# A change to a kernel

A Trainium2 kernel in raw Bass. Each change is traced through the code before it is run; then its result is given, and at the end why.

## The reference

~~~python
import numpy as np
import jax
import jax.numpy as jnp
def _softmax(x, axis=-1):
    return jax.nn.softmax(x, axis=axis)
def _gelu(x):
    return jax.nn.gelu(x, approximate=True)
def _silu(x):
    return jax.nn.silu(x)
def _sigmoid(x):
    return jax.nn.sigmoid(x)
def _layernorm(x, axis=-1, eps=1e-05):
    m = jnp.mean(x, axis=axis, keepdims=True)
    v = jnp.var(x, axis=axis, keepdims=True)
    return (x - m) / jnp.sqrt(v + eps)
def _scatter_add(tgt, idx, src, axis=0):
    return tgt.at[idx].add(src)
def _segment_sum(src, seg, n):
    return jax.ops.segment_sum(src, seg, n)
kernel_name = 'mk_seq_preln_d1_jaxref_r8_2949f0'
def setup_inputs(seed: int=0):
    np.random.seed(seed)
    _w = jnp.asarray
    def _L0_attn_setup():
        import jax, jax.numpy as jnp
        import numpy as np
        N_HEAD = 16
        key = jax.random.key(seed)
        k1, k2, k3 = jax.random.split(key, 3)
        B, T, C = (2, 256, 256)
        x = jax.random.normal(k1, (B, T, C), dtype=jnp.float32)
        w_attn = jax.random.normal(k2, (C, 3 * C), dtype=jnp.float32) * (1.0 / np.sqrt(C))
        w_proj = jax.random.normal(k3, (C, C), dtype=jnp.float32) * (1.0 / np.sqrt(C))
        return {'x': x, 'w_attn': w_attn, 'w_proj': w_proj}
    _L0_attn_in = _L0_attn_setup()
    def _L0_ffn_setup():
        import jax, jax.numpy as jnp
        import numpy as np
        B, S, D = (2, 256, 256)
        E, I, TOPK = (64, 96, 8)
        M = B * S
        CAP = 2 * (M * TOPK) // E
        def _moe(x, router_weight, gate_proj, up_proj, down_proj):
            b, s, d = x.shape
            xf = x.reshape(-1, d)
            m = xf.shape[0]
            logits = xf @ router_weight
            probs = jax.nn.softmax(logits.astype(jnp.float32), axis=-1)
            topw, topi = jax.lax.top_k(probs, TOPK)
            topw = topw / topw.sum(axis=-1, keepdims=True)
            flat_e = topi.reshape(-1)
            flat_w = topw.reshape(-1).astype(x.dtype)
            order = jnp.argsort(flat_e)
            se = flat_e[order]
            tok = order // TOPK
            counts = jax.ops.segment_sum(jnp.ones_like(flat_e), flat_e, num_segments=E)
            starts = jnp.cumsum(counts) - counts
            pos = jnp.arange(m * TOPK) - starts[se]
            valid = pos < CAP
            posc = jnp.minimum(pos, CAP - 1)
            xe = jnp.zeros((E, CAP, d), x.dtype).at[se, pos].set(xf[tok], mode='drop')
            h = jax.nn.silu(jnp.einsum('ecd,edi->eci', xe, gate_proj)) * jnp.einsum('ecd,edi->eci', xe, up_proj)
            ye = jnp.einsum('eci,eid->ecd', h, down_proj)
            contrib = jnp.where(valid[:, None], ye[se, posc], 0.0) * flat_w[order][:, None]
            out = jnp.zeros((m, d), x.dtype).at[tok].add(contrib)
            return out.reshape(b, s, d)
        key = jax.random.key(seed)
        k0, k1, k2, k3, k4 = jax.random.split(key, 5)
        return {'x': jax.random.normal(k0, (B, S, D), jnp.float32), 'router_weight': jax.random.normal(k1, (D, E), jnp.float32) * 0.02, 'gate_proj': jax.random.normal(k2, (E, D, I), jnp.float32) * 0.02, 'up_proj': jax.random.normal(k3, (E, D, I), jnp.float32) * 0.02, 'down_proj': jax.random.normal(k4, (E, I, D), jnp.float32) * 0.02}
    _L0_ffn_in = _L0_ffn_setup()
    _d = {'L0_attn_x': _L0_attn_in['x'], 'L0_attn_w_attn': _L0_attn_in['w_attn'], 'L0_attn_w_proj': _L0_attn_in['w_proj'], 'L0_ffn_router_weight': _L0_ffn_in['router_weight'], 'L0_ffn_gate_proj': _L0_ffn_in['gate_proj'], 'L0_ffn_up_proj': _L0_ffn_in['up_proj'], 'L0_ffn_down_proj': _L0_ffn_in['down_proj']}
    _x0 = _d['L0_attn_x']
    _d['L0_attn_x'] = jax.random.normal(jax.random.fold_in(jax.random.key(seed), 1), (8, 512, 256), dtype=_x0.dtype)
    del _x0
    return _d
def reference(L0_attn_x, L0_attn_w_attn, L0_attn_w_proj, L0_ffn_router_weight, L0_ffn_gate_proj, L0_ffn_up_proj, L0_ffn_down_proj):
    def _L0_attn_ref(x, w_attn, w_proj):
        import jax, jax.numpy as jnp
        import numpy as np
        N_HEAD = 16
        B, T, C = x.shape
        H = N_HEAD
        D = C // H
        qkv = x @ w_attn
        q, k, v = jnp.split(qkv, 3, axis=-1)
        q = q.reshape(B, T, H, D).transpose(0, 2, 1, 3)
        k = k.reshape(B, T, H, D).transpose(0, 2, 1, 3)
        v = v.reshape(B, T, H, D).transpose(0, 2, 1, 3)
        scale = 1.0 / np.sqrt(D).astype(np.float32)
        att = jnp.einsum('bhqd,bhkd->bhqk', q, k) * scale
        causal = jnp.tril(jnp.ones((T, T), dtype=bool))
        att = jnp.where(causal[None, None, :, :], att, jnp.float32(-jnp.inf))
        att = jax.nn.softmax(att, axis=-1)
        y = jnp.einsum('bhqk,bhkd->bhqd', att, v)
        y = y.transpose(0, 2, 1, 3).reshape(B, T, C)
        return y @ w_proj
    def _L0_ffn_ref(x, router_weight, gate_proj, up_proj, down_proj):
        import jax, jax.numpy as jnp
        import numpy as np
        B, S, D = (2, 256, 256)
        E, I, TOPK = (64, 96, 8)
        M = B * S
        CAP = 2 * (M * TOPK) // E
        def _moe(x, router_weight, gate_proj, up_proj, down_proj):
            b, s, d = x.shape
            xf = x.reshape(-1, d)
            m = xf.shape[0]
            logits = xf @ router_weight
            probs = jax.nn.softmax(logits.astype(jnp.float32), axis=-1)
            topw, topi = jax.lax.top_k(probs, TOPK)
            topw = topw / topw.sum(axis=-1, keepdims=True)
            flat_e = topi.reshape(-1)
            flat_w = topw.reshape(-1).astype(x.dtype)
            order = jnp.argsort(flat_e)
            se = flat_e[order]
            tok = order // TOPK
            counts = jax.ops.segment_sum(jnp.ones_like(flat_e), flat_e, num_segments=E)
            starts = jnp.cumsum(counts) - counts
            pos = jnp.arange(m * TOPK) - starts[se]
            valid = pos < CAP
            posc = jnp.minimum(pos, CAP - 1)
            xe = jnp.zeros((E, CAP, d), x.dtype).at[se, pos].set(xf[tok], mode='drop')
            h = jax.nn.silu(jnp.einsum('ecd,edi->eci', xe, gate_proj)) * jnp.einsum('ecd,edi->eci', xe, up_proj)
            ye = jnp.einsum('eci,eid->ecd', h, down_proj)
            contrib = jnp.where(valid[:, None], ye[se, posc], 0.0) * flat_w[order][:, None]
            out = jnp.zeros((m, d), x.dtype).at[tok].add(contrib)
            return out.reshape(b, s, d)
        return _moe(x, router_weight, gate_proj, up_proj, down_proj)
    x = L0_attn_x
    x = x + _L0_attn_ref(_layernorm(x, axis=-1), L0_attn_w_attn, L0_attn_w_proj)
    x = x + _L0_ffn_ref(_layernorm(x, axis=-1), L0_ffn_router_weight, L0_ffn_gate_proj, L0_ffn_up_proj, L0_ffn_down_proj)
    return x
_drawn_inputs = setup_inputs
def setup_inputs(seed=0):
    import zlib
    import numpy as np
    out = dict(_drawn_inputs(seed))
    spreads = {}
    factors = {'L0_ffn_router_weight': 8.0,
     'L0_ffn_gate_proj': 8.0,
     'L0_ffn_up_proj': 8.0,
     'L0_ffn_down_proj': 8.0}
    for name, (base, spread) in spreads.items():
        noise = np.random.default_rng([zlib.crc32(name.encode()), seed]).standard_normal(out[name].shape)
        drawn = base * np.exp(spread * noise) if base else spread * noise
        out[name] = jnp.asarray(drawn.astype(out[name].dtype))
    for name, factor in factors.items():
        out[name] = (out[name] * factor).astype(out[name].dtype)
    return out
~~~

## The kernel

This version passes the check below. Parts that the changes do not touch are left out, as marked.

~~~python
from contextlib import ExitStack
import concourse.bass as bass
from concourse import mybir
ALU = mybir.AluOpType
ACT = mybir.ActivationFunctionType
AX = mybir.AxisListType
F32 = mybir.dt.float32
BF16 = mybir.dt.bfloat16
I32 = mybir.dt.int32
U32 = mybir.dt.uint32
P = 128
B = 8
T = 512
C = 256
H = 16
D = 16
E = 64
I = 96
TOPK = 8
CAP = 128
N = B * T
TT = T // P
CC = C // P
GH = 4
NG = H // GH
ROWW = C + E
EPS = 1e-5
SCALE = 0.25
NEG = -1e30
QPART = (0, 0, 0, 1, 1, 2)
KPART = (0, 1, 2, 0, 1, 0)
KROWS = D * len(QPART)
MROWS = KROWS + 3
PAIRS = H // 2
LAG = PAIRS // 2
FILLS = (((0, 3, 0),), ((0, 2, 0), (0, 0, 384)), ((1, 3, 0),), ((1, 2, 0), (1, 0, 384)), ((0, 1, 0), (1, 1, 256)))
FP = len(FILLS)
NF = FP * PAIRS
MAXIMA = 4 * H
MBANKS = 3
ST_AT = {0: 0, 1: 512, 3: 896, 2: 1024}
PW = 1280
KB_OF_PART = ((0, 3), (1, 2))
def due(eng, sem, per, b, k, apart=None):
    if isinstance(b, int):
        if per * b + k > 0:
            eng.wait_ge(sem, per * b + k)
        return
    eng.wait_ge(sem, b * per + k)
    if apart is not None:
        eng.sem_inc(apart, 1)
def before(n):
    return n - MBANKS if n >= MBANKS else max(m for m in range(NF) if m % MBANKS == n) - NF
def maxima_by(n):
    pair, f = divmod(n, len(FILLS))
    return 8 * pair + sum(len(x) for x in FILLS[:f + 1])
def attention(nc, x, w_attn, w_proj, w_router, parts_d, acc0, acc1, table_d, maskT_d):
    x_v = x.rearrange("b (t p) c -> b p t c", p=P)
    acc0_v = acc0[0:N, :].rearrange("(b t p) c -> b p t c", t=TT, p=P)
    table_v = table_d.rearrange("(b t p) c -> b p t c", t=TT, p=P)
    with ExitStack() as ctx:
        def sb(name, shape, dt=F32):
            return ctx.enter_context(nc.sbuf_tensor(name, shape, dt))
        def sem(name):
            return ctx.enter_context(nc.semaphore(name))
# ... lines 66 to 81 left out
        rstd1 = sb("rstd1", [P, TT])
# ... lines 83 to 102 left out
        rstd2 = sb("rstd2", [P, TT])
        row = sb("row", [P, TT, ROWW])
# ... lines 105 to 112 left out
        wsum = sb("wsum", [P, TT])
        winv = sb("winv", [P, TT])
        chosenT = sb("chosenT", [P, T], BF16)
        ps_max = [ctx.enter_context(nc.psum_tensor(f"ps_max{n}", [P, T], F32)) for n in range(MBANKS)]
        ps_exp = [ctx.enter_context(nc.psum_tensor(f"ps_exp{n}", [P, T], F32)) for n in range(2)]
        ps_pv = ctx.enter_context(nc.psum_tensor("ps_pv", [P, T], F32))
        ps_jobs = [ctx.enter_context(nc.psum_tensor(f"ps_job{n}", [P, T], F32)) for n in range(2)]
        s_w = sem("weights_in")
        s_passed = sem("passed")
        s_zero = sem("zeros_ready")
        s_const = sem("consts_ready")
# ... lines 124 to 175 left out
        s_top = sem("topk_steps")
        s_ex = sem("router_exp_ready")
        s_rowst = sem("table_stored")
        s_ch_mm = sem("chosenT_in_psum")
        s_ch = sem("chosenT_ready")
        s_chst = sem("chosenT_stored")
        JOBS = [
            (0, 0, "yT", 0, -2), (0, 2, "yT", 1, -2), (0, 4, "npT", 3, -1),
            (1, 0, "proj", 0, -2), (1, 2, "proj", 1, -2), (1, 3, "xnT", 0, 1), (1, 4, "xnT", 1, 1),
# ... lines 185 to 191 left out
        ACT_AT = {
# ... lines 193 to 203 left out
            (7, 1): [("v", 1, 1)], (7, 4): [("ch", 0, -2)],
        }
        DVE_AT = {
            (0, 0): [("stat1", 0, 1), ("stat1", 1, 1)], (0, 1): [("stat1", 2, 1), ("stat1", 3, 1)],
            (0, 2): [("aggr1", 0, 1), ("neg0", 3, -1), ("neg1", 3, -1)],
            (0, 3): [("neg2", 3, -1), ("neg3", 3, -1)],
            (1, 0): [("shift1", 0, 1)], (1, 1): [("proj", 0, -2)], (1, 3): [("proj", 1, -2)],
            (2, 0): [("neg0", 0, 0), ("neg1", 0, 0)], (2, 1): [("neg2", 0, 0), ("neg3", 0, 0)],
            (2, 2): [("qk", 0, 1)], (2, 3): [("stat2", 0, -2), ("stat2", 1, -2)],
            (2, 4): [("stat2", 2, -2), ("stat2", 3, -2)],
            (3, 0): [("qk", 1, 1)], (3, 1): [("aggr2", 0, -2)], (3, 2): [("qk", 2, 1)], (3, 3): [("shift2", 0, -2)],
            (4, 0): [("qk", 3, 1), ("neg0", 1, 0)], (4, 1): [("neg1", 1, 0), ("neg2", 1, 0), ("neg3", 1, 0)],
            (5, 3): [("top8", 0, -2)], (5, 4): [("cut", 0, -2)],
            (6, 0): [("neg0", 2, 0), ("neg1", 2, 0)], (6, 1): [("neg2", 2, 0), ("neg3", 2, 0)],
            (6, 2): [("choose", 0, -2)], (6, 4): [("o", 0, -1)],
            (7, 0): [("o", 1, -1)], (7, 1): [("w0", 0, -2), ("w1", 0, -2)], (7, 2): [("o", 2, -1), ("w2", 0, -2)],
            (7, 3): [("o", 3, -1), ("w3", 0, -2)],
        }
        POOL_AT = {
            (0, 3): [("rstd1", 0, 1)], (3, 0): [("part3", 0, 1)], (3, 2): [("rstd2", 0, -2), ("part3", 1, 1)],
            (4, 0): [("part3", 2, 1)], (4, 2): [("part3", 3, 1)],
        }
        TAKEN = {"xnT": (s_xnT, 2), "qk": (s_rest, 4), "v": (s_v, 2), "npT": (s_npT, 4), "o": (s_y, 4),
                 "yT": (s_yT, 2), "proj": (s_x2, 2), "x2T": (s_x2T, 2), "lg": (s_lg, 1), "ch": (s_ch, 1)}
        BANK = {(name, k): n % 2 for n, (_, _, name, k, _) in enumerate(JOBS)}
        def there(rep, off):
            return 0 <= rep + off < B
        def expo(i, rep, p):
            if p < LAG:
                return (i - 1, (rep - 1) % 2, 2 * (p + LAG)) if there(rep, -1) else None
            return (i, rep % 2, 2 * (p - LAG)) if there(rep, 0) else None
        def walk(eng, body):
            for i in range(-1, 3):
                body(i, i)
            with eng.Fori(3, B - 2, 2) as i:
                body(i, 3)
                body(i + 1, 4)
            for i in range(B - 1, B + 2):
                body(i, i)
        block = ctx.enter_context(nc.Block())
        @block.sync
        def _(sp):
            def body(i, rep):
                on = lambda off: 0 <= rep + off < B
                def negmax_rows(b, par, g):
                    due(sp, s_npT, NG, b, g + 1)
                    for n in range(3):
                        sp.dma_start(Qs[par][KROWS + n:KROWS + n + 1, GH * g:GH * g + GH, :],
                                     npT[GH * n:GH * n + GH, :]).then_inc(s_nrow[g], 16)
                if on(1):
                    due(sp, s_xn, TT, i, TT)
                    sp.dma_start(xa[:, :, :], x_v[i + 1]).then_inc(s_xa, 16)
                if on(-1):
                    negmax_rows(i - 1, (rep - 1) % 2, 3)
                if on(-2):
                    due(sp, s_x2, 2, i - 3, 2)
                    sp.dma_start(xb[:, :, :], x_v[i - 2]).then_inc(s_xb, 16)
                if on(-2):
                    due(sp, s_x2, 2, i - 2, 2)
                    sp.dma_start(acc0_v[i - 2], x2[:, :, :]).then_inc(s_x2st, 16)
                if on(0):
                    negmax_rows(i, rep % 2, 0)
                if on(1):
                    due(sp, s_p3, 4, i + 1, 4)
                    for n in range(3):
                        sp.dma_start(parts_d[i + 1, n].rearrange("(g p) t -> p g t", p=P),
                                     part[n][:, :, :]).then_inc(s_pst, 16)
                if on(0):
                    negmax_rows(i, rep % 2, 1)
                if on(1):
                    due(sp, s_pst, 48, i + 1, 48, apart=s_passed)
                    par = (rep + 1) % 2
                    for half in range(2):
                        if on(-1) and half == 0:
                            due(sp, s_sT, NF, i - 1, NF)
                        if on(0) and half == 1:
                            due(sp, s_s, NF, i, NF // 2 + 1)
                        h0 = half * H // 2
                        for st, off, which in ((Ks, C, KPART), (Qs, 0, QPART)):
                            for n, m in enumerate(which):
                                src = parts_d[i + 1, m, off:off + C, :].rearrange("(h d) t -> d h t", d=D)
                                sp.dma_start(st[par][D * n:D * n + D, h0:h0 + H // 2, :],
                                             src[:, h0:h0 + H // 2, :]).then_inc(s_stk[half], 16)
                if on(0):
                    negmax_rows(i, rep % 2, 2)
                if isinstance(i, int) and i == 0:
                    sp.wait_ge(s_zero, 1)
                    sp.dma_start(acc0[N:N + P, :], zeros[:, :]).then_inc(s_acc, 16)
                    sp.dma_start(acc1.rearrange("(t p) c -> p t c", p=P),
                                 zeros[:, :].unsqueeze(1).to_broadcast([P, N // P + 1, C])).then_inc(s_acc, 16)
                if on(-2):
                    due(sp, s_top, 15, i - 2, 15)
                    sp.dma_start(table_v[i - 2], row[:, :, :]).then_inc(s_rowst, 16)
                    due(sp, s_ch, 1, i - 2, 1)
                    sp.dma_start(maskT_d[i - 2], chosenT[:, :]).then_inc(s_chst, 16)
            walk(sp, body)
            sp.wait_ge(s_acc, 32)
            sp.wait_ge(s_x2st, 16 * B)
            sp.wait_ge(s_rowst, 16 * B)
            sp.wait_ge(s_chst, 16 * B)
        @block.gpsimd
        def _(pool):
            pool.memset(zeros[:, :], 0.0).then_inc(s_zero, 1)
            for m in (ident, identb, causal):
                pool.memset(m[:, :], 0.0).then_inc(s_id0, 1)
            pool.memset(minus_half[:, :], -0.5).then_inc(s_const, 1)
            pool.wait_ge(s_id0, 3)
            for m in (ident, identb):
                pool.affine_select(out=m[:, :], in_=m[:, :], compare_op=ALU.not_equal, fill=1.0, base=0,
                                   pattern=[[-1, P]], channel_multiplier=1).then_inc(s_const, 1)
            diag = causal[:, T - P:T]
            pool.affine_select(out=diag, in_=diag, compare_op=ALU.is_ge, fill=NEG, base=0,
                               pattern=[[-1, P]], channel_multiplier=1).then_inc(s_const, 1)
            for v in Va:
                pool.memset(v[:, :, :, D:2 * D], 1.0).then_inc(s_vones, 1)
            pool.wait_ge(s_const, 4)
            def rstd(s_mv, s_ve, s_rs, mv, ve, out, b):
                due(pool, s_mv, TT, b, TT, apart=s_passed)
                pool.tensor_scalar(ve[:, :], mv[:, :, 1], EPS, None, ALU.add).then_inc(s_ve, 1)
                due(pool, s_ve, 1, b, 1)
                pool.tensor_tensor(out[:, :], ve[:, :], minus_half[:, 0:TT], ALU.pow).then_inc(s_rs, 1)
            def body(i, rep):
                for p in range(PAIRS):
                    for f in range(FP):
                        if (e := expo(i, rep, p)) is not None:
                            b, _, h0 = e
                            n = FP * (h0 // 2) + f
                            if f == FP - 1:
                                at = h0 % (2 * GH)
                                diag, blocks = pT[:, at:at + 2, ST_AT[2]:ST_AT[2] + P], 2
                            else:
                                v = pT[:, (h0 + f // 2) % (2 * GH), :].rearrange("p (a n) -> p a n", n=P)
                                diag, blocks = (v[:, 0:1, :], 1) if f % 2 == 0 else (v[:, 4:8:3, :], 2)
                            due(pool, s_exp, NF, b, n + 1, apart=s_passed)
                            pool.affine_select(out=diag, in_=diag, compare_op=ALU.is_ge, fill=0.0, base=0,
                                               pattern=[[0, blocks], [1, P]], channel_multiplier=-1)\
                                .then_inc(s_msk, 1)
                        for name, k, off in POOL_AT.get((p, f), ()):
                            if not there(rep, off):
                                continue
                            b = i + off
                            if name == "rstd1":
                                due(pool, s_xn, TT, b, 0)
                                rstd(s_mv1, s_ve1, s_rs1, mv1, ve1, rstd1, b)
                            if name == "rstd2":
                                due(pool, s_row, TT, b, 0)
                                rstd(s_mv2, s_ve2, s_rs2, mv2, ve2, rstd2, b)
                            if name == "part3":
                                due(pool, s_pst, 48, b, 0)
                                due(pool, s_p2, 4, b, k + 1)
                                pool.tensor_tensor(part[2][:, k, :], rest[:, k % 2, :], part[1][:, k, :],
                                                   ALU.subtract).then_inc(s_p3, 1)
            walk(pool, body)
        @block.scalar
        def _(act):
# ... lines 359 to 366 left out
            def take(name, k, b, par):
# ... lines 368 to 419 left out
                    due(act, s_x2T_mm, 2, b, k + 1)
                    act.activation(xn2T[:, k, :], ps_job[:, :], ACT.Copy).then_inc(s_x2T, 1)
                if name == "ch":
                    due(act, s_chst, 16, b, 0)
                    due(act, s_ch_mm, 1, b, 1)
                    act.activation(chosenT[:, :], job_b[:, 0:T], ACT.Copy).then_inc(s_ch, 1)
            def body(i, rep):
                for p in range(PAIRS):
                    for f in range(FP):
                        if (e := expo(i, rep, p)) is not None:
                            b, _, h0 = e
                            n = FP * (h0 // 2) + f
                            if f == 0:
                                due(act, s_pv, NG, b, h0 // GH - 1)
                            due(act, s_sT, NF, b, n + 1)
                            at = (h0 + f // 2) % (2 * GH)
                            if f == FP - 1:
                                at = h0 % (2 * GH)
                                dst = pT[:, at:at + 2, ST_AT[2]:PW]
                                src = ps_exp[n % 2][:, :].rearrange("p (h n) -> p h n", h=2)
                            else:
                                c = T * (f % 2)
                                dst, src = pT[:, at, c:c + T], ps_exp[n % 2][:, :]
                            act.activation(dst, src, ACT.Exp, scale=SCALE).then_inc(s_exp, 1)
                        for name, k, off in ACT_AT.get((p, f), ()):
                            if there(rep, off):
                                take(name, k, i + off, (rep + off) % 2)
            walk(act, body)
        @block.tensor
        def _(pe):
            pe.wait_ge(s_const, 4)
            pe.wait_ge(s_w, 48)
            pe.wait_ge(s_ones, 2)
            pe.wait_ge(s_vones, 2)
# ... lines 454 to 514 left out
            def body(i, rep):
                last = {BANK[j[2], j[3]]: (j, i - 1) for j in JOBS if there(rep - 1, j[4])}
                for p in range(PAIRS):
                    for f in range(FP):
                        if there(rep, 0):
                            if f == 0 and p % (PAIRS // 2) == 0:
                                due(pe, s_stk[p // (PAIRS // 2)], 192, i, 192)
                            max_fill(i, rep % 2, p, f)
                        if (e := expo(i, rep, p)) is not None:
                            exp_fill(*e, f)
                        for j in JOBS:
                            _, _, name, k, off = j
                            if j[0:2] != (p, f) or not there(rep, off):
                                continue
                            bank = BANK[name, k]
                            if bank in last:
                                (_, _, lname, lk, loff), li = last[bank]
                                taken, per = TAKEN[lname]
                                due(pe, taken, per, li + loff, lk + 1)
                            job(name, k, i + off)
                            last[bank] = (j, i)
                        if f in (1, 3):
                            off = 0 if p >= 6 else -1
                            if there(rep, off):
                                g = (p + 2) // 2 % NG
                                value_part(i + off, (rep + off) % 2, g, p % 2, f // 2)
# ... lines 541 to 576 left out
        def _(dve):
            for k in Ks:
                dve.memset(k[KROWS:P, :, :], 1.0).then_inc(s_ones, 1)
            dve.wait_ge(s_const, 4)
            def negmax(b, g, step):
                m = rowmax[:, :, GH * g:GH * g + GH]
                if step == 0:
                    due(dve, s_np_mm, NG, b, g)
                    due(dve, s_max, MAXIMA, b, 4 * GH * (g + 1))
                    dve.tensor_scalar(nparts[:, :, 0, :], m, -1.0, None, ALU.mult).then_inc(s_np, 1)
                    return
                due(dve, s_np, 4 * NG, b, 4 * g + step)
                if step == 1:
                    dve.scalar_tensor_tensor(out=nrest[:, :, :], in0=m, scalar=-1.0, in1=nparts[:, :, 0, :],
                                             op0=ALU.mult, op1=ALU.subtract).then_inc(s_np, 1)
                if step == 2:
                    dve.tensor_copy(nparts[:, :, 1, :], nrest[:, :, :]).then_inc(s_np, 1)
                if step == 3:
                    dve.tensor_tensor(nparts[:, :, 2, :], nrest[:, :, :], nparts[:, :, 1, :],
                                      ALU.subtract).then_inc(s_np, 1)
# ... lines 597 to 615 left out
            def take(name, k, b):
# ... lines 617 to 658 left out
                if name == "w1":
                    due(dve, s_top, 15, b, 12)
                    dve.tensor_reduce(wsum[:, :], wts[:, :, :], AX.X, ALU.add).then_inc(s_top, 1)
                if name == "w2":
                    due(dve, s_top, 15, b, 13)
                    dve.reciprocal(winv[:, :], wsum[:, :]).then_inc(s_top, 1)
                if name == "w3":
                    due(dve, s_rowst, 16, b, 0)
                    due(dve, s_top, 15, b, 14)
                    dve.tensor_tensor(row[:, :, C:ROWW], wts[:, :, :],
                                      winv[:, :].unsqueeze(2).to_broadcast([P, TT, E]), ALU.mult).then_inc(s_top, 1)
            def body(i, rep):
                for p in range(PAIRS):
                    for f in range(FP):
                        if there(rep, 0):
                            n = FP * p + f
                            due(dve, s_s, NF, i, n + 1, apart=s_passed)
                            for head, qb, at in FILLS[f]:
                                h, w, o = 2 * p + head, P * (qb + 1), T * (n % MBANKS) + at
                                dve.tensor_tensor_reduce(junk[:, o:o + w], ps_max[n % MBANKS][:, at:at + w],
                                                         causal[:, T - w:T], 1.0, 0.0, ALU.add, ALU.max,
                                                         rowmax[:, qb, h:h + 1]).then_inc(s_max, 1)
                        for name, k, off in DVE_AT.get((p, f), ()):
                            if not there(rep, off):
                                continue
                            if name[:3] == "neg":
                                negmax(i + off, k, int(name[3]))
                            elif name[:-1] in ("stat", "aggr", "shift"):
                                norm_step(name, k, i + off)
                            else:
                                take(name, k, i + off)
            walk(dve, body)
def experts(nc, gate, up, down, acc, table_d, maskT_d, out):
    GRP = 4
    RING = 2 * GRP
    LEAD = 6
    with ExitStack() as ctx:
        def sb(name, shape, dt=F32):
            return ctx.enter_context(nc.sbuf_tensor(name, shape, dt))
        def sem(name):
            return ctx.enter_context(nc.semaphore(name))
        HALF = CAP // 2
        picked = sb("picked", [P, N], BF16)
        count = sb("count", [P, N + CAP])
        ranks = sb("ranks", [P, HALF])
        found = sb("found", [P, HALF], U32)
        spread = sb("spread", [P, CAP])
        pick = sb("pick", [P, E])
        ident = sb("ident2", [P, P])
# ... lines 708 to 724 left out
        ps_idx = ctx.enter_context(nc.psum_tensor("ps_idx", [P, 512], F32))
        ps_x = [ctx.enter_context(nc.psum_tensor(f"ps_x{n}", [P, 512], F32)) for n in range(2)]
        ps_h = [ctx.enter_context(nc.psum_tensor(f"ps_h{n}", [P, 512], F32)) for n in range(2)]
        ps_y = [ctx.enter_context(nc.psum_tensor(f"ps_y{n}", [P, 512], F32)) for n in range(2)]
        s_pk = sem("picked_in")
        s_passed = sem("passed2")
        s_cst = sem("consts2_ready")
        s_cf = sem("const2_fill")
        s_cnt = sem("count_ready")
        s_fnd = sem("found_ready")
        s_spr = sem("spread_ready")
        s_idx_mm = sem("idx_in_psum")
        s_idx = sem("idx_ready")
# ... lines 738 to 759 left out
        out_v = out.rearrange("b (t p) c -> b p t c", p=P)
        @block.sync
        def _(sp):
            sp.dma_start(picked[:, :].rearrange("p (b t) -> p b t", b=B),
                         maskT_d.rearrange("b p t -> p b t")).then_inc(s_pk, 16)
            def load(q, n):
                sp.dma_start(wg[:, n, :, :], gate_v[q]).then_inc(s_w[n], 16)
                sp.dma_start(wu[:, n, :, :], up_v[q]).then_inc(s_w[n], 16)
                sp.dma_start(wd[:, n, :, :], down_v[q]).then_inc(s_w[n], 16)
            load(0, 0)
            load(1, 1)
            with sp.Fori(1, E // RING) as r:
                for n in range(2):
                    sp.wait_ge(s_y_mm, r * RING + (GRP * (n + 1) - RING))
                    load(r * 2 + n, n)
            sp.wait_ge(s_sc[0], 16 * E // 2)
            sp.wait_ge(s_sc[1], 16 * E // 2)
            for b in range(B):
                if b >= 2:
                    sp.wait_ge(s_res, b - 1)
                sp.dma_start(ga[:, b % 2, :, :], acc_v[0][b]).then_inc(s_in[b % 2], 16)
                sp.dma_start(gb[:, b % 2, :, :], acc_v[1][b]).then_inc(s_in[b % 2], 16)
            for n in range(2):
                sp.wait_ge(s_out[n], 16 * B // 2)
        @block.gpsimd
        def _(pool):
            pool.memset(ident[:, :], 0.0).then_inc(s_cf, 1)
            pool.memset(pick[:, :], 0.0).then_inc(s_cf, 1)
            pool.memset(spread[:, :], 0.0).then_inc(s_cf, 1)
            pool.iota(count[:, N:N + CAP], pattern=[[1, CAP]], base=1, channel_multiplier=0,
                      allow_small_or_imprecise_dtypes=True).then_inc(s_cst, 1)
            for n in range(2):
                pool.wait_ge(s_cst, n + 1)
                pool.iota(ranks[HALF * n:HALF * n + HALF, :], pattern=[[1, HALF]], base=1 + HALF * n,
                          channel_multiplier=0, allow_small_or_imprecise_dtypes=True).then_inc(s_cst, 1)
            pool.wait_ge(s_cf, 3)
            pool.wait_ge(s_cst, 3)
            pool.affine_select(out=ident[:, :], in_=ident[:, :], compare_op=ALU.not_equal, fill=1.0, base=0,
                               pattern=[[-1, P]], channel_multiplier=1).then_inc(s_cst, 1)
            for n in range(2):
                pool.wait_ge(s_cst, n + 4)
                half = pick[HALF * n:HALF * n + HALF, :]
                pool.affine_select(out=half, in_=half, compare_op=ALU.not_equal, fill=1.0, base=0,
                                   pattern=[[-1, E]], channel_multiplier=1).then_inc(s_cst, 1)
            def gather(e, k):
                pool.wait_ge(s_gi, e + 1)
                pool.sem_inc(s_passed, 1)
                pool.indirect_dma_start(out=xe[:, k, :], out_offset=None, in_=table_d,
                                        in_offset=bass.IndirectOffsetOnAxis(ap=gidx[:, k:k + 1], axis=0))\
                    .then_inc(s_xe[k], 16)
            def add(e, k):
                n = k % 2
                pool.wait_ge(s_ys, e + 1)
                if not (isinstance(e, int) and e < 2):
                    pool.wait_ge(s_sc[n], e * 8 - 8 * n)
                pool.sem_inc(s_passed, 1)
                pool.indirect_dma_start(out=acc[n], out_offset=bass.IndirectOffsetOnAxis(ap=sidx[:, k:k + 1], axis=0),
                                        in_=ys[:, k % 4, :], in_offset=None, bounds_check=N + CAP - 1,
                                        oob_is_err=True, compute_op=ALU.add).then_inc(s_sc[n], 16)
            for k in range(LEAD):
                gather(k, k)
            for k in range(RING):
                gather(k + LEAD, (k + LEAD) % RING)
                add(k, k)
            with pool.Fori(RING, E - 2 * RING + 1, RING) as e:
                for k in range(RING):
                    gather(e + (k + LEAD), (k + LEAD) % RING)
                    add(e + k, k)
            for k in range(RING):
                if k + LEAD < RING:
                    gather(E - RING + k + LEAD, k + LEAD)
                add(E - RING + k, k)
            pool.wait_ge(s_sc[0], 16 * E // 2)
            pool.wait_ge(s_sc[1], 16 * E // 2)
        @block.vector
        def _(dve):
            dve.wait_ge(s_pk, 16)
            dve.wait_ge(s_cst, 6)
            dve.tensor_tensor_scan(count[:, 0:N], picked[:, :], picked[:, :], 0.0, ALU.add, ALU.max)\
               .then_inc(s_cnt, 1)
            dve.wait_ge(s_cnt, 1)
            for n in range(HALF // 8):
                dve.max_index(found[:, 8 * n:8 * n + 8], ranks[:, 8 * n:8 * n + 8], count[:, :]).then_inc(s_fnd, 1)
            dve.wait_ge(s_fnd, HALF // 8)
            for n in range(2):
                dve.tensor_copy(spread[HALF * n:HALF * n + HALF, HALF * n:HALF * n + HALF],
                                found[HALF * n:HALF * n + HALF, :]).then_inc(s_spr, 1)
            dve.wait_ge(s_idx_mm, 1)
            dve.tensor_scalar(src_idx[:, :], ps_idx[:, 0:E], float(N - 1), None, ALU.min).then_inc(s_idx, 1)
            dve.tensor_copy(dst_idx[:, :], ps_idx[:, 0:E]).then_inc(s_idx, 1)
            dve.wait_ge(s_idx, 2)
# ... lines 851 to 890 left out
        def _(act):
            def step(e, n):
                act.wait_ge(s_xT_mm, e + 1)
                if not (isinstance(e, int) and e < 2):
                    act.wait_ge(s_h_mm, e - 1)
                act.activation(xeT[:, n, :, :].rearrange("p a t -> p (a t)"), ps_x[n][:, 0:2 * CAP],
                               ACT.Copy).then_inc(s_xT, 1)
            def squash(e, n):
                act.wait_ge(s_h_mm, e + 1)
                if not (isinstance(e, int) and e < 2):
                    act.wait_ge(s_ga, e - 1)
                act.activation(th[:, n, :], ps_h[n][0:I, 0:CAP], ACT.Tanh, scale=0.5).then_inc(s_th, 1)
            step(0, 0)
            for e in range(2):
                step(e + 1, (e + 1) % 2)
                squash(e, e)
            with act.Fori(2, E - 2, 2) as e:
                for n in range(2):
                    step(e + (n + 1), (n + 1) % 2)
                    squash(e + n, n)
            step(E - 1, 1)
            squash(E - 2, 0)
            squash(E - 1, 1)
            for b in range(B):
                act.wait_ge(s_res, b + 1)
                act.dma_start(out_v[b], res[:, b % 2, :, :]).then_inc(s_out[b % 2], 16)
        @block.tensor
        def _(pe):
            pe.wait_ge(s_cst, 6)
            pe.wait_ge(s_spr, 2)
            pe.matmul(ps_idx[:, 0:E], spread[:, :], pick[:, :], start=True, stop=True).then_inc(s_idx_mm, 1)
            def turn(e, k, waited):
                n = k % 2
# ... lines 924 to 968 left out
def layer_kernel(nc, x, w_attn, w_proj, w_router, gate, up, down, out):
    parts_d = nc.dram_tensor("parts_d", [B, 3, 2 * C, T], BF16, kind="Internal").ap()
    acc = [nc.dram_tensor(f"acc{n}_d", [N + CAP, C], F32, kind="Internal").ap() for n in range(2)]
    table_d = nc.dram_tensor("table_d", [N, ROWW], F32, kind="Internal").ap()
    maskT_d = nc.dram_tensor("maskT_d", [B, P, T], BF16, kind="Internal").ap()
    attention(nc, x, w_attn, w_proj, w_router, parts_d, acc[0], acc[1], table_d, maskT_d)
    experts(nc, gate, up, down, acc, table_d, maskT_d, out)
_INS = ["L0_attn_x", "L0_attn_w_attn", "L0_attn_w_proj", "L0_ffn_router_weight", "L0_ffn_gate_proj",
        "L0_ffn_up_proj", "L0_ffn_down_proj"]
_OUTS = [((B, T, C), "float32")]
def kernel(**inputs):
# ... lines 980 to 985 left out
    for name in _INS:
        a = _np.ascontiguousarray(inputs[name])
        arrays[f"in_{name}_dram"] = a
        args.append(nc.dram_tensor(f"in_{name}_dram", a.shape, _mybir.dt.from_np(a.dtype), kind="ExternalInput").ap())
    for i, (shape, dtype) in enumerate(_OUTS):
        dt = _mybir.dt.from_np(_np.dtype(dtype))
        args.append(nc.dram_tensor(f"out_{i}_dram", shape, dt, kind="ExternalOutput").ap())
# ... lines 993 to 997 left out
~~~

## The check

Each version is built for the chip and then run in the instruction-level simulator with its race detector on. The run must end, and the outputs must be finite and agree with the reference within bounds. A version can fail by a data race, a semaphore race, a deadlock, NaN or inf, wrong values, a read of memory that it has not written, or a refusal by the build. The simulator fills memory that was never written with NaN and refuses most reads of bytes that still belong to an earlier tile.

## Change 1, to the kernel above

~~~diff
--- before.py
+++ after.py
@@ -39,6 +39,8 @@
 MAXIMA = 4 * H
 MBANKS = 3
 ST_AT = {0: 0, 1: 512, 3: 896, 2: 1024}
+HALF = CAP // 2
+RANK_STEPS = 5 + HALF // 8
 PW = 1280
 KB_OF_PART = ((0, 3), (1, 2))
 def due(eng, sem, per, b, k, apart=None):
@@ -54,7 +56,7 @@
 def maxima_by(n):
     pair, f = divmod(n, len(FILLS))
     return 8 * pair + sum(len(x) for x in FILLS[:f + 1])
-def attention(nc, x, w_attn, w_proj, w_router, parts_d, acc0, acc1, table_d, maskT_d):
+def attention(nc, x, w_attn, w_proj, w_router, parts_d, acc0, acc1, table_d, first):
     x_v = x.rearrange("b (t p) c -> b p t c", p=P)
     acc0_v = acc0[0:N, :].rearrange("(b t p) c -> b p t c", t=TT, p=P)
     table_v = table_d.rearrange("(b t p) c -> b p t c", t=TT, p=P)
@@ -113,6 +115,12 @@
         wsum = sb("wsum", [P, TT])
         winv = sb("winv", [P, TT])
         chosenT = sb("chosenT", [P, T], BF16)
+        chosen_before = sb("chosen_before", [P, 1])
+        count = sb("count", [P, T + HALF])
+        far = sb("far", [P, 1])
+        found = sb("found", [P, HALF], U32)
+        moved = sb("moved", [P, HALF])
+        ranks = count[:, T:T + HALF]
         ps_max = [ctx.enter_context(nc.psum_tensor(f"ps_max{n}", [P, T], F32)) for n in range(MBANKS)]
         ps_exp = [ctx.enter_context(nc.psum_tensor(f"ps_exp{n}", [P, T], F32)) for n in range(2)]
         ps_pv = ctx.enter_context(nc.psum_tensor("ps_pv", [P, T], F32))
@@ -178,7 +186,7 @@
         s_rowst = sem("table_stored")
         s_ch_mm = sem("chosenT_in_psum")
         s_ch = sem("chosenT_ready")
-        s_chst = sem("chosenT_stored")
+        s_rk = sem("rank_steps")
         JOBS = [
             (0, 0, "yT", 0, -2), (0, 2, "yT", 1, -2), (0, 4, "npT", 3, -1),
             (1, 0, "proj", 0, -2), (1, 2, "proj", 1, -2), (1, 3, "xnT", 0, 1), (1, 4, "xnT", 1, 1),
@@ -204,15 +212,18 @@
             (7, 1): [("v", 1, 1)], (7, 4): [("ch", 0, -2)],
         }
         DVE_AT = {
-            (0, 0): [("stat1", 0, 1), ("stat1", 1, 1)], (0, 1): [("stat1", 2, 1), ("stat1", 3, 1)],
-            (0, 2): [("aggr1", 0, 1), ("neg0", 3, -1), ("neg1", 3, -1)],
-            (0, 3): [("neg2", 3, -1), ("neg3", 3, -1)],
+            (0, 0): [("neg0", 3, -1), ("neg1", 3, -1)], (0, 1): [("neg2", 3, -1), ("neg3", 3, -1), ("stat1", 0, 1)],
+            (0, 2): [("stat1", 1, 1), ("stat1", 2, 1)],
+            (0, 3): [("stat1", 3, 1), ("aggr1", 0, 1)],
             (1, 0): [("shift1", 0, 1)], (1, 1): [("proj", 0, -2)], (1, 3): [("proj", 1, -2)],
             (2, 0): [("neg0", 0, 0), ("neg1", 0, 0)], (2, 1): [("neg2", 0, 0), ("neg3", 0, 0)],
             (2, 2): [("qk", 0, 1)], (2, 3): [("stat2", 0, -2), ("stat2", 1, -2)],
             (2, 4): [("stat2", 2, -2), ("stat2", 3, -2)],
             (3, 0): [("qk", 1, 1)], (3, 1): [("aggr2", 0, -2)], (3, 2): [("qk", 2, 1)], (3, 3): [("shift2", 0, -2)],
             (4, 0): [("qk", 3, 1), ("neg0", 1, 0)], (4, 1): [("neg1", 1, 0), ("neg2", 1, 0), ("neg3", 1, 0)],
+            (3, 4): [("count", 0, -3)], (4, 2): [("find", 0, -3)], (4, 3): [("find", 1, -3)],
+            (4, 4): [("find", 2, -3)], (5, 0): [("find", 3, -3)], (5, 1): [("find", 4, -3)],
+            (5, 2): [("find", 5, -3)], (6, 3): [("find", 6, -3)], (7, 4): [("find", 7, -3), ("keep", 0, -3)],
             (5, 3): [("top8", 0, -2)], (5, 4): [("cut", 0, -2)],
             (6, 0): [("neg0", 2, 0), ("neg1", 2, 0)], (6, 1): [("neg2", 2, 0), ("neg3", 2, 0)],
             (6, 2): [("choose", 0, -2)], (6, 4): [("o", 0, -1)],
@@ -220,7 +231,7 @@
             (7, 3): [("o", 3, -1), ("w3", 0, -2)],
         }
         POOL_AT = {
-            (0, 3): [("rstd1", 0, 1)], (3, 0): [("part3", 0, 1)], (3, 2): [("rstd2", 0, -2), ("part3", 1, 1)],
+            (0, 4): [("rstd1", 0, 1)], (3, 0): [("part3", 0, 1)], (3, 2): [("rstd2", 0, -2), ("part3", 1, 1)],
             (4, 0): [("part3", 2, 1)], (4, 2): [("part3", 3, 1)],
         }
         TAKEN = {"xnT": (s_xnT, 2), "qk": (s_rest, 4), "v": (s_v, 2), "npT": (s_npT, 4), "o": (s_y, 4),
@@ -238,7 +249,7 @@
             with eng.Fori(3, B - 2, 2) as i:
                 body(i, 3)
                 body(i + 1, 4)
-            for i in range(B - 1, B + 2):
+            for i in range(B - 1, B + 3):
                 body(i, i)
         block = ctx.enter_context(nc.Block())
         @block.sync
@@ -258,6 +269,9 @@
                 if on(-2):
                     due(sp, s_x2, 2, i - 3, 2)
                     sp.dma_start(xb[:, :, :], x_v[i - 2]).then_inc(s_xb, 16)
+                if on(-3):
+                    due(sp, s_top, 15, i - 3, 15)
+                    sp.dma_start(table_v[i - 3], row[:, :, :]).then_inc(s_rowst, 16)
                 if on(-2):
                     due(sp, s_x2, 2, i - 2, 2)
                     sp.dma_start(acc0_v[i - 2], x2[:, :, :]).then_inc(s_x2st, 16)
@@ -291,19 +305,21 @@
                     sp.dma_start(acc0[N:N + P, :], zeros[:, :]).then_inc(s_acc, 16)
                     sp.dma_start(acc1.rearrange("(t p) c -> p t c", p=P),
                                  zeros[:, :].unsqueeze(1).to_broadcast([P, N // P + 1, C])).then_inc(s_acc, 16)
-                if on(-2):
-                    due(sp, s_top, 15, i - 2, 15)
-                    sp.dma_start(table_v[i - 2], row[:, :, :]).then_inc(s_rowst, 16)
-                    due(sp, s_ch, 1, i - 2, 1)
-                    sp.dma_start(maskT_d[i - 2], chosenT[:, :]).then_inc(s_chst, 16)
             walk(sp, body)
             sp.wait_ge(s_acc, 32)
             sp.wait_ge(s_x2st, 16 * B)
             sp.wait_ge(s_rowst, 16 * B)
-            sp.wait_ge(s_chst, 16 * B)
         @block.gpsimd
         def _(pool):
             pool.memset(zeros[:, :], 0.0).then_inc(s_zero, 1)
+            pool.iota(far[:, :], pattern=[[0, 1]], base=N - T, channel_multiplier=0,
+                      allow_small_or_imprecise_dtypes=True).then_inc(s_const, 1)
+            pool.iota(ranks, pattern=[[1, HALF]], base=1, channel_multiplier=0,
+                      allow_small_or_imprecise_dtypes=True).then_inc(s_const, 1)
+            pool.wait_ge(s_const, 2)
+            for half in (far[HALF:P, :], ranks[HALF:P, :]):
+                pool.tensor_scalar(half, half, float(HALF), None, ALU.add).then_inc(s_const, 1)
+            pool.wait_ge(s_const, 4)
             for m in (ident, identb, causal):
                 pool.memset(m[:, :], 0.0).then_inc(s_id0, 1)
             pool.memset(minus_half[:, :], -0.5).then_inc(s_const, 1)
@@ -316,7 +332,7 @@
                                pattern=[[-1, P]], channel_multiplier=1).then_inc(s_const, 1)
             for v in Va:
                 pool.memset(v[:, :, :, D:2 * D], 1.0).then_inc(s_vones, 1)
-            pool.wait_ge(s_const, 4)
+            pool.wait_ge(s_const, 8)
             def rstd(s_mv, s_ve, s_rs, mv, ve, out, b):
                 due(pool, s_mv, TT, b, TT, apart=s_passed)
                 pool.tensor_scalar(ve[:, :], mv[:, :, 1], EPS, None, ALU.add).then_inc(s_ve, 1)
@@ -420,7 +436,7 @@
                     due(act, s_x2T_mm, 2, b, k + 1)
                     act.activation(xn2T[:, k, :], ps_job[:, :], ACT.Copy).then_inc(s_x2T, 1)
                 if name == "ch":
-                    due(act, s_chst, 16, b, 0)
+                    due(act, s_rk, RANK_STEPS, b - 1, 2)
                     due(act, s_ch_mm, 1, b, 1)
                     act.activation(chosenT[:, :], job_b[:, 0:T], ACT.Copy).then_inc(s_ch, 1)
             def body(i, rep):
@@ -447,7 +463,7 @@
             walk(act, body)
         @block.tensor
         def _(pe):
-            pe.wait_ge(s_const, 4)
+            pe.wait_ge(s_const, 8)
             pe.wait_ge(s_w, 48)
             pe.wait_ge(s_ones, 2)
             pe.wait_ge(s_vones, 2)
@@ -577,7 +593,7 @@
         def _(dve):
             for k in Ks:
                 dve.memset(k[KROWS:P, :, :], 1.0).then_inc(s_ones, 1)
-            dve.wait_ge(s_const, 4)
+            dve.wait_ge(s_const, 8)
             def negmax(b, g, step):
                 m = rowmax[:, :, GH * g:GH * g + GH]
                 if step == 0:
@@ -667,6 +683,33 @@
                     due(dve, s_top, 15, b, 14)
                     dve.tensor_tensor(row[:, :, C:ROWW], wts[:, :, :],
                                       winv[:, :].unsqueeze(2).to_broadcast([P, TT, E]), ALU.mult).then_inc(s_top, 1)
+            def rank(name, k, b, first_batch):
+                if name == "count":
+                    if not first_batch:
+                        due(dve, s_rk, RANK_STEPS, b, 0)
+                        dve.tensor_copy(chosen_before[:, :], count[:, T - 1:T]).then_inc(s_rk, 1)
+                    else:
+                        dve.memset(chosen_before[:, :], 0.0).then_inc(s_rk, 1)
+                    due(dve, s_rk, RANK_STEPS, b, 1)
+                    due(dve, s_ch, 1, b, 1, apart=s_passed)
+                    dve.tensor_tensor_scan(count[:, 0:T], chosenT[:, :], chosenT[:, :], chosen_before[:, 0:1],
+                                           ALU.add, ALU.max).then_inc(s_rk, 1)
+                if name == "find":
+                    if k == 0:
+                        due(dve, s_rk, RANK_STEPS, b, 2, apart=s_passed)
+                    dve.max_index(found[:, 8 * k:8 * k + 8], ranks[:, 8 * k:8 * k + 8], count[:, :]).then_inc(s_rk, 1)
+                if name == "keep":
+                    due(dve, s_rk, RANK_STEPS, b, 2 + HALF // 8)
+                    dve.tensor_scalar(moved[:, :], found[:, :], float(T), far[:, 0:1], ALU.is_ge, ALU.mult)\
+                       .then_inc(s_rk, 1)
+                    due(dve, s_rk, RANK_STEPS, b, 3 + HALF // 8)
+                    if first_batch:
+                        dve.tensor_tensor(first[:, :], moved[:, :], found[:, :], ALU.add).then_inc(s_rk, 2)
+                    else:
+                        dve.tensor_tensor(moved[:, :], moved[:, :], found[:, :], ALU.add).then_inc(s_rk, 1)
+                        due(dve, s_rk, RANK_STEPS, b, 4 + HALF // 8)
+                        dve.scalar_tensor_tensor(out=first[:, :], in0=first[:, :], scalar=-float(T), in1=moved[:, :],
+                                                 op0=ALU.add, op1=ALU.min).then_inc(s_rk, 1)
             def body(i, rep):
                 for p in range(PAIRS):
                     for f in range(FP):
@@ -685,10 +728,12 @@
                                 negmax(i + off, k, int(name[3]))
                             elif name[:-1] in ("stat", "aggr", "shift"):
                                 norm_step(name, k, i + off)
+                            elif name in ("count", "find", "keep"):
+                                rank(name, k, i + off, rep + off == 0)
                             else:
                                 take(name, k, i + off)
             walk(dve, body)
-def experts(nc, gate, up, down, acc, table_d, maskT_d, out):
+def experts(nc, gate, up, down, acc, table_d, first, out):
     GRP = 4
     RING = 2 * GRP
     LEAD = 6
@@ -697,11 +742,6 @@
             return ctx.enter_context(nc.sbuf_tensor(name, shape, dt))
         def sem(name):
             return ctx.enter_context(nc.semaphore(name))
-        HALF = CAP // 2
-        picked = sb("picked", [P, N], BF16)
-        count = sb("count", [P, N + CAP])
-        ranks = sb("ranks", [P, HALF])
-        found = sb("found", [P, HALF], U32)
         spread = sb("spread", [P, CAP])
         pick = sb("pick", [P, E])
         ident = sb("ident2", [P, P])
@@ -726,12 +766,9 @@
         ps_x = [ctx.enter_context(nc.psum_tensor(f"ps_x{n}", [P, 512], F32)) for n in range(2)]
         ps_h = [ctx.enter_context(nc.psum_tensor(f"ps_h{n}", [P, 512], F32)) for n in range(2)]
         ps_y = [ctx.enter_context(nc.psum_tensor(f"ps_y{n}", [P, 512], F32)) for n in range(2)]
-        s_pk = sem("picked_in")
         s_passed = sem("passed2")
         s_cst = sem("consts2_ready")
         s_cf = sem("const2_fill")
-        s_cnt = sem("count_ready")
-        s_fnd = sem("found_ready")
         s_spr = sem("spread_ready")
         s_idx_mm = sem("idx_in_psum")
         s_idx = sem("idx_ready")
@@ -760,8 +797,6 @@
         out_v = out.rearrange("b (t p) c -> b p t c", p=P)
         @block.sync
         def _(sp):
-            sp.dma_start(picked[:, :].rearrange("p (b t) -> p b t", b=B),
-                         maskT_d.rearrange("b p t -> p b t")).then_inc(s_pk, 16)
             def load(q, n):
                 sp.dma_start(wg[:, n, :, :], gate_v[q]).then_inc(s_w[n], 16)
                 sp.dma_start(wu[:, n, :, :], up_v[q]).then_inc(s_w[n], 16)
@@ -786,18 +821,11 @@
             pool.memset(ident[:, :], 0.0).then_inc(s_cf, 1)
             pool.memset(pick[:, :], 0.0).then_inc(s_cf, 1)
             pool.memset(spread[:, :], 0.0).then_inc(s_cf, 1)
-            pool.iota(count[:, N:N + CAP], pattern=[[1, CAP]], base=1, channel_multiplier=0,
-                      allow_small_or_imprecise_dtypes=True).then_inc(s_cst, 1)
-            for n in range(2):
-                pool.wait_ge(s_cst, n + 1)
-                pool.iota(ranks[HALF * n:HALF * n + HALF, :], pattern=[[1, HALF]], base=1 + HALF * n,
-                          channel_multiplier=0, allow_small_or_imprecise_dtypes=True).then_inc(s_cst, 1)
             pool.wait_ge(s_cf, 3)
-            pool.wait_ge(s_cst, 3)
             pool.affine_select(out=ident[:, :], in_=ident[:, :], compare_op=ALU.not_equal, fill=1.0, base=0,
                                pattern=[[-1, P]], channel_multiplier=1).then_inc(s_cst, 1)
             for n in range(2):
-                pool.wait_ge(s_cst, n + 4)
+                pool.wait_ge(s_cst, n + 1)
                 half = pick[HALF * n:HALF * n + HALF, :]
                 pool.affine_select(out=half, in_=half, compare_op=ALU.not_equal, fill=1.0, base=0,
                                    pattern=[[-1, E]], channel_multiplier=1).then_inc(s_cst, 1)
@@ -833,17 +861,10 @@
             pool.wait_ge(s_sc[1], 16 * E // 2)
         @block.vector
         def _(dve):
-            dve.wait_ge(s_pk, 16)
-            dve.wait_ge(s_cst, 6)
-            dve.tensor_tensor_scan(count[:, 0:N], picked[:, :], picked[:, :], 0.0, ALU.add, ALU.max)\
-               .then_inc(s_cnt, 1)
-            dve.wait_ge(s_cnt, 1)
-            for n in range(HALF // 8):
-                dve.max_index(found[:, 8 * n:8 * n + 8], ranks[:, 8 * n:8 * n + 8], count[:, :]).then_inc(s_fnd, 1)
-            dve.wait_ge(s_fnd, HALF // 8)
+            dve.wait_ge(s_cst, 3)
             for n in range(2):
-                dve.tensor_copy(spread[HALF * n:HALF * n + HALF, HALF * n:HALF * n + HALF],
-                                found[HALF * n:HALF * n + HALF, :]).then_inc(s_spr, 1)
+                dve.tensor_scalar(spread[HALF * n:HALF * n + HALF, HALF * n:HALF * n + HALF],
+                                  first[HALF * n:HALF * n + HALF, :], float(N - T), None, ALU.add).then_inc(s_spr, 1)
             dve.wait_ge(s_idx_mm, 1)
             dve.tensor_scalar(src_idx[:, :], ps_idx[:, 0:E], float(N - 1), None, ALU.min).then_inc(s_idx, 1)
             dve.tensor_copy(dst_idx[:, :], ps_idx[:, 0:E]).then_inc(s_idx, 1)
@@ -916,7 +937,7 @@
                 act.dma_start(out_v[b], res[:, b % 2, :, :]).then_inc(s_out[b % 2], 16)
         @block.tensor
         def _(pe):
-            pe.wait_ge(s_cst, 6)
+            pe.wait_ge(s_cst, 3)
             pe.wait_ge(s_spr, 2)
             pe.matmul(ps_idx[:, 0:E], spread[:, :], pick[:, :], start=True, stop=True).then_inc(s_idx_mm, 1)
             def turn(e, k, waited):
@@ -970,9 +991,9 @@
     parts_d = nc.dram_tensor("parts_d", [B, 3, 2 * C, T], BF16, kind="Internal").ap()
     acc = [nc.dram_tensor(f"acc{n}_d", [N + CAP, C], F32, kind="Internal").ap() for n in range(2)]
     table_d = nc.dram_tensor("table_d", [N, ROWW], F32, kind="Internal").ap()
-    maskT_d = nc.dram_tensor("maskT_d", [B, P, T], BF16, kind="Internal").ap()
-    attention(nc, x, w_attn, w_proj, w_router, parts_d, acc[0], acc[1], table_d, maskT_d)
-    experts(nc, gate, up, down, acc, table_d, maskT_d, out)
+    with nc.sbuf_tensor("first_token", [P, HALF], F32) as first:
+        attention(nc, x, w_attn, w_proj, w_router, parts_d, acc[0], acc[1], table_d, first)
+        experts(nc, gate, up, down, acc, table_d, first, out)
 _INS = ["L0_attn_x", "L0_attn_w_attn", "L0_attn_w_proj", "L0_ffn_router_weight", "L0_ffn_gate_proj",
         "L0_ffn_up_proj", "L0_ffn_down_proj"]
 _OUTS = [((B, T, C), "float32")]
~~~

### Trace

1. Hunks, in order.
   - Module constants `HALF` = 64 and `RANK_STEPS` = 5 + 64 // 8 = 13.
   - `attention` takes `first` in place of `maskT_d`.
   - New SBUF: `chosen_before`, `count` [P, 576], `far`, `found`, `moved`; `ranks` is a view of `count`.
   - `s_chst` is dropped and `s_rk` added.
   - `DVE_AT` moves stat1/aggr1 and neg, and adds count/find/keep at offset -3. `POOL_AT` moves `rstd1` to (0, 4).
   - `walk` ends at B + 2 = 10.
   - SP stores `table_v[i - 3]` early in the body; the mask store goes.
   - Pool constants: two iotas and two tensor_scalars on `s_const`; the waits for 4 become 8.
   - ACT "ch" waits on `s_rk`.
   - DVE gains `rank`, called with `rep + off == 0`.
   - `experts` loses picked/count/ranks/found and their semaphores; `s_cst` counts 3; `spread` comes from `first`.
   - `layer_kernel` allocates `first_token` around both phases.

2. `s_const`: two iotas give 2, the pool waits for 2, two tensor_scalars give 4, the pool waits for 4. Then `minus_half`, two identities and the diagonal give 8. PE, DVE and Pool wait for 8, so every constant is complete there. The slices `[HALF:P]` start at partition 64 in SBUF, and the in-place adds follow a completion wait.

3. `s_cst` in `experts`: `ident` gives 1, the `pick` halves wait for 1 and 2 and give 2 and 3. DVE and PE wait for 3. The `spread` memset is covered because the affine selects follow `pool.wait_ge(s_cf, 3)`. Closed.

4. `s_rk` total per batch: count adds 1 + 1, find adds 8, keep adds 1 + 2 in the first-batch form and 1 + 1 + 1 in the other. Both make 13, matching `RANK_STEPS`. Keep waits for 10, then 11, then 12, each being the full count of preceding DVE steps. Could `then_inc(s_rk, 2)` be refused? The Trainium skill's key constraints speak of compute increments of 1. No printed builder check enforces that, so it stays a small risk.

5. Does dropping `s_chst` expose `chosenT`? Its reader is now the scan. "ch" for batch b waits for 13(b - 1) + 2, which is the scan of b - 1. For b = 0 the value is -11 and `due` returns. In body i, "ch" at (7, 4) handles i - 2 while count at (3, 4) handles i - 3, whose `s_ch` was raised in body i - 1. No cycle, and the write-after-read is ordered.

6. Does the moved table store deadlock? In body i, SP waits for `s_top` = 15(i - 3) + 15, met by w3 of batch i - 3 in body i - 1. w3 for batch i - 2 waits for `s_rowst` = 16(i - 2), which is the store of batch i - 3, issued near the start of body i. Batches 0..7 are stored in bodies 3..10, giving 128 = 16 * B. `norm_step` is partly left out, but a wait on that same count would be met the same way.

7. Moved `DVE_AT` entries: neg steps of group 3 now run at (0, 0) and (0, 1), before the npT job at (0, 4). aggr1 at (0, 3) precedes rstd1 at (0, 4), and shift1 follows at (1, 0). The order holds in program order. `count`, `found` and `moved` add under 3 KiB per partition; the total cannot be formed.

8. The arithmetic, if each batch is treated as intended. A match at local index i in batch b becomes i - 512(7 - b) after the later subtractions, then + 3584 gives 512b + i, the token. An unfilled rank gives 512 + j + 3584 = 4096 + j at batch 0, then 512 + j after seven subtractions, then 4096 + j at the end. For partitions 64..127 `far` is 3648, giving 4160 + j. A repeated count in a later batch gives an index of at least 0, while the earlier entry minus 512 is negative, so `min` keeps the earlier one. The formula is right.

9. Which batches get `first_batch`? The call is `rank(name, k, i + off, rep + off == 0)` with off = -3, so it is true when rep is 3. `walk` peels i = -1, 0, 1, 2 with rep = i, for which `there(rep, -3)` is false. Then comes `eng.Fori(3, B - 2, 2)` with `body(i, 3)` and `body(i + 1, 4)`. The loop covers i = 3 and 5. Its first half is emitted once, with rep fixed at 3.
   - Trip i = 3: b = 0, `first_batch` true. Correct.
   - Second half, i + 1 = 4: rep 4, b = 1, false. Correct.
   - Trip i = 5: b = 2, rep still 3, `first_batch` still true. Wrong.
   - i + 1 = 6: b = 3, false. Tail bodies 7..10: b = 4..7, false.

10. Effect of b = 2 taking the first-batch path. `dve.memset(chosen_before[:, :], 0.0)` discards the counts of batches 0 and 1, so the scan starts again at 0. Then `dve.tensor_tensor(first[:, :], moved[:, :], found[:, :], ALU.add)` overwrites `first`, erasing every position found in tokens 0..1023. The semaphores do not notice, since that path also adds 13, and the waits 13b + 1 and 13b + 2 are met. The writes to `chosen_before` and `first` stay ordered behind batch 1's waited steps on DVE, so no race comes of it.

11. What the final indices look like. A match in batch 2 at i becomes i - 2560 + 3584 = 1024 + i, a valid token. The reference keeps the first 128 tokens per expert from token 0 on. With 4096 * 8 / 64 = 512 choices per expert on average, about 64 per batch, the right rows lie mostly in batches 0 and 1. The kernel gives them to tokens from 1024 on.

12. Could this end as an out-of-bounds access instead? A rank unfilled in batches 2..7 would end at 4096 + j - 2560 + 3584 = 5120 + j, above the bounds check 4223. Those six batches hold about 384 choices per expert against 128 ranks, so with random normal weights every rank should fill. The indices then stay inside the table.

13. Weighing. The repeated first-batch path at i = 5 is certain on every schedule. It gives finite outputs with the expert contribution missing from early tokens and added to later ones. The increment of 2 and an underfilled expert are lesser possibilities. The forecast is wrong values.

Verdict before the run: it gives wrong values (chance of passing: 4 in 100).

### Result

The version gave wrong values.

~~~text
output 0 (8, 512, 256): relative error 1.231e+00 (under 2e-2 is asked for); farthest at (1, 488, 142): -0.0719432607293129 for 35.777984619140625
~~~

## Trying a fix

Step 9 found it: `rep + off == 0` holds at i = 5 too, so batch 2 restarts the count and overwrites `first`, as step 10 says. That fits the relative error 1.231e+00 at (1, 488, 142). One path for every batch needs seeded state, and it keeps the loop.

~~~diff
--- before.py
+++ after.py
@@ -437,5 +437,5 @@
                     act.activation(xn2T[:, k, :], ps_job[:, :], ACT.Copy).then_inc(s_x2T, 1)
                 if name == "ch":
-                    due(act, s_rk, RANK_STEPS, b - 1, 2)
+                    due(act, s_rk, RANK_STEPS, b - 1, 4)
                     due(act, s_ch_mm, 1, b, 1)
                     act.activation(chosenT[:, :], job_b[:, 0:T], ACT.Copy).then_inc(s_ch, 1)
@@ -594,4 +594,6 @@
             for k in Ks:
                 dve.memset(k[KROWS:P, :, :], 1.0).then_inc(s_ones, 1)
+            dve.memset(count[:, T - 1:T], 0.0).then_inc(s_rk, 1)
+            dve.memset(first[:, :], float(2 * N)).then_inc(s_rk, 1)
             dve.wait_ge(s_const, 8)
             def negmax(b, g, step):
@@ -684,12 +686,9 @@
                     dve.tensor_tensor(row[:, :, C:ROWW], wts[:, :, :],
                                       winv[:, :].unsqueeze(2).to_broadcast([P, TT, E]), ALU.mult).then_inc(s_top, 1)
-            def rank(name, k, b, first_batch):
+            def rank(name, k, b):
                 if name == "count":
-                    if not first_batch:
-                        due(dve, s_rk, RANK_STEPS, b, 0)
-                        dve.tensor_copy(chosen_before[:, :], count[:, T - 1:T]).then_inc(s_rk, 1)
-                    else:
-                        dve.memset(chosen_before[:, :], 0.0).then_inc(s_rk, 1)
-                    due(dve, s_rk, RANK_STEPS, b, 1)
+                    due(dve, s_rk, RANK_STEPS, b, 2)
+                    dve.tensor_copy(chosen_before[:, :], count[:, T - 1:T]).then_inc(s_rk, 1)
+                    due(dve, s_rk, RANK_STEPS, b, 3)
                     due(dve, s_ch, 1, b, 1, apart=s_passed)
                     dve.tensor_tensor_scan(count[:, 0:T], chosenT[:, :], chosenT[:, :], chosen_before[:, 0:1],
@@ -697,18 +696,15 @@
                 if name == "find":
                     if k == 0:
-                        due(dve, s_rk, RANK_STEPS, b, 2, apart=s_passed)
+                        due(dve, s_rk, RANK_STEPS, b, 4, apart=s_passed)
                     dve.max_index(found[:, 8 * k:8 * k + 8], ranks[:, 8 * k:8 * k + 8], count[:, :]).then_inc(s_rk, 1)
                 if name == "keep":
-                    due(dve, s_rk, RANK_STEPS, b, 2 + HALF // 8)
+                    due(dve, s_rk, RANK_STEPS, b, 4 + HALF // 8)
                     dve.tensor_scalar(moved[:, :], found[:, :], float(T), far[:, 0:1], ALU.is_ge, ALU.mult)\
                        .then_inc(s_rk, 1)
-                    due(dve, s_rk, RANK_STEPS, b, 3 + HALF // 8)
-                    if first_batch:
-                        dve.tensor_tensor(first[:, :], moved[:, :], found[:, :], ALU.add).then_inc(s_rk, 2)
-                    else:
-                        dve.tensor_tensor(moved[:, :], moved[:, :], found[:, :], ALU.add).then_inc(s_rk, 1)
-                        due(dve, s_rk, RANK_STEPS, b, 4 + HALF // 8)
-                        dve.scalar_tensor_tensor(out=first[:, :], in0=first[:, :], scalar=-float(T), in1=moved[:, :],
-                                                 op0=ALU.add, op1=ALU.min).then_inc(s_rk, 1)
+                    due(dve, s_rk, RANK_STEPS, b, 5 + HALF // 8)
+                    dve.tensor_tensor(moved[:, :], moved[:, :], found[:, :], ALU.add).then_inc(s_rk, 1)
+                    due(dve, s_rk, RANK_STEPS, b, 6 + HALF // 8)
+                    dve.scalar_tensor_tensor(out=first[:, :], in0=first[:, :], scalar=-float(T), in1=moved[:, :],
+                                             op0=ALU.add, op1=ALU.min).then_inc(s_rk, 1)
             def body(i, rep):
                 for p in range(PAIRS):
@@ -730,5 +726,5 @@
                                 norm_step(name, k, i + off)
                             elif name in ("count", "find", "keep"):
-                                rank(name, k, i + off, rep + off == 0)
+                                rank(name, k, i + off)
                             else:
                                 take(name, k, i + off)
~~~

Zero in `count[:, T - 1:T]` starts the sum, and 8192 in `first` leaves 7680 at batch 0, above every `moved`, so `min` takes the new value. Later batches then keep both states. The two seeds raise `s_rk` by 2 before batch 0, so each wait on it rises by 2 and each batch still adds 13. A missed wait could race, but all printed ones are moved and no space is added. A fault hidden behind the wrong values is the main risk. Chance of passing: 88 in 100.

The patched version passed the check.

The run confirms that one path for all batches, with `count` and `first` seeded before the walk, gives correct values, and that the waits on `s_rk` raised by 2 leave no race or deadlock in the simulator; the patched version was not run on a chip. It cures the fault. The loop and the counting by batch stay; the first-batch branches go, and the increment of 2 with them. The seeds and the moved waits were tested together, not one by one.

## Why change 1 failed

A Python condition on `rep` is settled when the body is emitted, not on each trip. Under `eng.Fori(3, B - 2, 2)` it may only select what is the same for every i that the body serves: the parity of the batch or whether a batch exists, as the other uses printed here do, but not which batch is the first.

Before the change, `experts` scanned all N tokens of `picked` in one instruction that starts from 0.0, so no code had to single out a batch.

The code decides this. The emitted instructions themselves select the wrong tokens, so a chip would give wrong values as well (not run).

The trace in hindsight. Step 9 decided it by unrolling `walk` and finding `rep` fixed at 3 for i = 3 and i = 5; steps 10 and 11 carried it to the values.

The result settles two doubts for the simulator. The `then_inc(s_rk, 2)` of step 4 was neither refused nor reported. The out-of-bounds index of step 12, 5120 + j against 4223, was not reported either; its claim that every rank fills was an estimate from 384 expected choices. Step 6 leaned in part on left-out `norm_step`. The patched version does not have the increment of 2.

To carry over. When a change tests a build-time argument inside a body that a runtime loop repeats, check that the answer is right for every trip that the emitted body serves; here list every i that `body(i, 3)` serves.
